# A change to a kernel

A Trainium2 kernel in raw Bass. Each change is traced through the code before it is run; then its result is given, and at the end why.

## The inputs

From the reference program:

~~~python
kernel_name = 'mk_lm_tower_d2_tok_ids2048_r4_cb4768'
~~~

The reference program's inputs, by name, type and shape:

~~~text
x: int32 [16, 128]
L0_tok_weight: float32 [32000, 512]
L0_tok_extra: float32 [4, 512]
L0_attn_ln1_g: float32 [512]
L0_attn_ln1_b: float32 [512]
L0_attn_ln2_g: float32 [512]
L0_attn_ln2_b: float32 [512]
L0_attn_wq: float32 [512, 512]
L0_attn_bq: float32 [512]
L0_attn_wkv: float32 [512, 64]
L0_attn_bkv: float32 [64]
L0_attn_wo: float32 [512, 512]
L0_attn_bo: float32 [512]
L0_attn_wfc: float32 [512, 2048]
L0_attn_bfc: float32 [2048]
L0_attn_wproj: float32 [2048, 512]
L0_attn_bproj: float32 [512]
L0_ffn_Wg: float32 [16, 512]
L0_ffn_W1: float32 [16, 352, 512]
L0_ffn_W3: float32 [16, 352, 512]
L0_ffn_W2: float32 [16, 512, 352]
L0_ffn_Ws1: float32 [704, 512]
L0_ffn_Ws3: float32 [704, 512]
L0_ffn_Ws2: float32 [512, 704]
L1_attn_Wq: bfloat16 [512, 512]
L1_attn_bq: bfloat16 [512]
L1_attn_Wk: bfloat16 [512, 512]
L1_attn_bk: bfloat16 [512]
L1_attn_Wv: bfloat16 [512, 512]
L1_attn_bv: bfloat16 [512]
L1_attn_Wo: bfloat16 [512, 512]
L1_attn_bo: bfloat16 [512]
L1_ffn_Wg1: float32 [8, 512]
L1_ffn_Wg2: float32 [8, 8]
L1_ffn_Wup: float32 [8, 256, 512]
L1_ffn_bup: float32 [8, 256]
L1_ffn_Wdown: float32 [8, 512, 256]
L1_ffn_bdown: float32 [8, 512]
~~~

## The kernel

This version passes the check below. Parts that the changes do not touch are left out, as marked.

~~~python
from contextlib import ExitStack, contextmanager
import concourse.bass as bass
from concourse import mybir
from concourse.alu_op_type import AluOpType as ALU
ACT = mybir.ActivationFunctionType
AX = mybir.AxisListType
F32 = mybir.dt.float32
F32R = mybir.dt.float32r
BF16 = mybir.dt.bfloat16
I32 = mybir.dt.int32
U32 = mybir.dt.uint32
P = 128
D = 512
KC = D // P
TILES = 16
GT = 4
GROUPS = TILES // GT
GN = GT * P
TOKENS = TILES * P
EPS = 1e-5
OVER_FIRST = 31996
HEADS, HD = 16, 32
QUADS = 4
UH = 8
UNITS = 2 * GT
ATT0_SCALE = HD ** -0.5
# ... lines 27 to 32 stand in the diff
        self.engine, self.semaphore = engine, semaphore
        self.before, self.inside, self.turns = 0, 0, 0
    def note(self, instruction):
        instruction.then_inc(self.semaphore, 1)
        self.inside += 1
    def value(self):
        return self.turns + (self.before + self.inside)
    def settle(self, passed=None):
        self.engine.wait_ge(self.semaphore, self.value())
        if passed is not None:
            self.engine.sem_inc(passed, 1)
    @contextmanager
    def loop(self, count, each):
        self.before, self.inside = self.before + self.inside, 0
        with self.engine.Fori(0, count) as i:
            self.turns = i * each
            yield i
        assert self.inside == each, (self.inside, each)
        self.before, self.inside, self.turns = self.before + count * each, 0, 0
def wait_alone(engine, semaphore, value, passed):
    engine.wait_ge(semaphore, value)
    engine.sem_inc(passed, 1)
class Norm:
    def __init__(self, k, name):
# ... lines 57 to 62 left out
        self.passed = k.sem(f"{name}_passed")
def norm_vector(v, steps, norm, turn, source, target):
    for j in range(GT):
        steps.note(v.bn_stats(norm.stats[:, j, :], source(j)))
    steps.settle(norm.passed)
    for j in range(GT):
        steps.note(v.bn_aggr(norm.mv[:, j, :], norm.stats[:, j, :]))
    steps.settle()
    v.tensor_scalar(norm.veps[:, :], norm.mv[:, :, 1], EPS, None, ALU.add).then_inc(norm.veps_ready, 1)
    v.wait_ge(norm.rstd_ready, turn + 1)
    for j in range(GT):
        last = v.tensor_scalar(target(j), source(j), norm.mv[:, j, 0:1], norm.rstd[:, j:j + 1],
                               ALU.subtract, ALU.mult)
    return last
def norm_gpsimd(pool, k, norm, turn):
    pool.wait_ge(norm.veps_ready, turn + 1)
    pool.tensor_tensor(norm.rstd[:, :], norm.veps[:, :], k.minus_half[:, :], ALU.pow)\
        .then_inc(norm.rstd_ready, 1)
class Core:
# ... lines 82 to 84 left out
    def sb(self, name, shape, dt=F32):
        return self.scope.enter_context(self.nc.sbuf_tensor(name, shape, dt))
    def ps(self, name, shape, dt=F32):
        return self.scope.enter_context(self.nc.psum_tensor(name, shape, dt))
    def sem(self, name):
        semaphore = self.nc.alloc_semaphore(name=name)
        self.semaphores.append(semaphore)
        return semaphore
# ... lines 93 to 101 left out
def row_chunks(w):
    return w.rearrange("(c p) n -> p c n", p=P)
def constants(k):
    k.ident = k.sb("ident", [P, P])
# ... lines 106 to 108 left out
    with k.nc.Block() as block:
        @block.gpsimd
        def _(pool):
            pool.memset(k.ident[:, :], 0.0).then_inc(made, 1)
# ... lines 113 to 119 left out
def attention_first(k, d):
# ... lines 121 to 125 left out
    ln_g = k.sb("ln1_g", [P, KC])
    ln_b = k.sb("ln1_b", [P, KC])
# ... lines 128 to 137 left out
    aT = k.sb("aT", [P, KC, GN])
# ... lines 139 to 150 left out
    ps_a = ps_s[:, :, :, :].rearrange("p a b c -> p (a b c)")
    ids_in = k.sem("ids_in")
    weights_in = k.sem("att0_weights_in")
# ... lines 154 to 157 left out
    x0_ready, a_ready = k.sem("x0_ready"), k.sem("a_ready")
    residual_ready = k.sem("residual_ready")
    t_ready, aT_ready = k.sem("att0_t_ready"), k.sem("aT_ready")
# ... lines 161 to 166 left out
    with k.nc.Block() as block:
        @block.sync
        def _(sp):
            sp.dma_start(ids[:, :], d["ids"]).then_inc(ids_in, 16)
            for dst, src in ((wq, row_chunks(d["wq"])), (wk4, row_chunks(d["wk4"])), (wv, row_chunks(d["wv"])),
                             (wo, row_chunks(d["wo"]))):
                sp.dma_start(dst[:, :, :], src).then_inc(weights_in, 16)
            for dst, src in ((ln_g, d["ln1_g"]), (ln_b, d["ln1_b"]), (bq, d["bq"]), (bk4, d["bk4"]),
                             (bv_rows, d["bv"].to_broadcast([P, HD])), (bo_rows, d["bo"].to_broadcast([P, D]))):
                sp.dma_start(dst[:, :], src).then_inc(weights_in, 16)
        WEIGHTS = 16 * 10
        @block.gpsimd
        def _(pool):
# ... lines 180 to 182 left out
            pool.affine_select(out=mask[:, :], in_=mask[:, :], compare_op=ALU.is_ge, fill=MASKED, base=0,
                               pattern=[[0, GN // P], [-1, P]], channel_multiplier=1).then_inc(mask_made, 1)
# ... lines 185 to 190 left out
            def group(g):
                norm_gpsimd(pool, k, norm0, g)
                norm_gpsimd(pool, k, norm1, g)
                wait_alone(pool, a_ready, g + 1, pool_passed)
                for j in range(GT):
                    t = x[:, bass.ds(g * GT + j, 1), :].rearrange("p a n -> p (a n)")
                    last = pool.tensor_tensor(t, t, bo_rows[:, :], ALU.add)
                last.then_inc(residual_ready, 1)
            pool.wait_ge(weights_in, WEIGHTS)
# ... lines 200 to 202 left out
        def _(v):
            v.sem_inc(x1_done, FIRST)
            v.sem_inc(shifted, FIRST)
            steps = Steps(v, dve)
            v.wait_ge(ids_in, 16)
            v.tensor_scalar(over[:, :], ids[:, :], OVER_FIRST, 0, ALU.subtract, ALU.max).then_inc(over_ready, 1)
# ... lines 209 to 215 left out
            def tile(buf, g, j):
                return buf[:, bass.ds(g * GT + j, 1), :].rearrange("p a n -> p (a n)")
            def normalise(g, first):
                steps.note(norm_vector(v, steps, norm0, g, lambda j: tile(h, g, j), lambda j: tile(x, g, j)))
                steps.settle(norm0.passed)
                if not first:
                    wait_alone(v, t_ready, g * KC, norm1.passed)
                norm_vector(v, steps, norm1, g, lambda j: tile(x, g, j), lambda j: a[:, j, :])\
                    .then_inc(a_ready, 1)
            def shift(g, u):
# ... lines 226 to 229 left out
                v.tensor_tensor(prob[:, u % 2, :, :], s, top[:, u % 2, :, :].to_broadcast([P, UH, P]),
                                ALU.subtract).then_inc(shifted, 1)
            def divide(g, u):
# ... lines 233 to 237 left out
                half = u % 2
# ... lines 239 to 242 left out
            def residual(g, b):
                v.wait_ge(wo_ready, g * GT + (b + 1))
                v.tensor_tensor(tile(x, g, b), ps_m[1][:, :], tile(x, g, b), ALU.add).then_inc(x1_done, 1)
            def group(g, last):
                if not last:
                    normalise(g + 1, False)
                v.wait_ge(v_mm, g + 1)
                v.tensor_tensor(vals[:, :, 0:HD], ps_m[1][:, 0:GT * HD].rearrange("p (t n) -> p t n", t=GT),
                                bv_rows[:, :].rearrange("p (t n) -> p t n", t=1).to_broadcast([P, GT, HD]),
                                ALU.add).then_inc(v_done, 1)
                v.wait_ge(residual_ready, g + 1)
                shift(g, 0)
                shift(g, 1)
                for u in range(UNITS):
                    if u + 2 < UNITS:
                        shift(g, u + 2)
                    if u % 2 == 0 and u >= 2:
                        residual(g, u // 2 - 1)
                    divide(g, u)
                residual(g, GT - 1)
            v.wait_ge(weights_in, WEIGHTS)
# ... lines 264 to 269 left out
        def _(act):
            act.sem_inc(ot_done, FIRST)
            act.wait_ge(weights_in, WEIGHTS)
            def turn(g):
                for c in range(KC):
                    act.wait_ge(t_ready, g * KC + (c + 1))
                    act.activation(aT[:, c, :], ps_a[:, c * GN:(c + 1) * GN], ACT.Identity,
                                   bias=ln_b[:, c:c + 1], scale=ln_g[:, c:c + 1]).then_inc(aT_ready, 1)
            def group(g, last):
                for c in range(KC + 1):
                    act.wait_ge(qk_mm, g * (KC + 1) + (c + 1))
                    out, bias = (qT[:, c, :], bq[:, c:c + 1]) if c < KC else (kT[:, :], bk4[:, :])
                    act.activation(out, ps_m[c % 2][:, :], ACT.Identity, bias=bias).then_inc(qk_done, 1)
# ... lines 283 to 288 left out
                def turned_heads(b):
                    act.wait_ge(ot_ready, g * GT + (b + 1))
                    act.copy(oT[:, :, :], ps_m[0][:, :].rearrange("p (c n) -> p c n", c=KC)).then_inc(ot_done, 1)
                exponent(0)
                exponent(1)
                for u in range(UNITS):
                    act.wait_ge(pt_ready, g * UNITS + (u + 1))
                    act.copy(probT[:, u % 2, :, :], ps_t[:, :, :]).then_inc(pt_done, 1)
# ... lines 297 to 306 left out
        def _(pe):
            def turn(g, first):
                pe.wait_ge(a_ready, g + 1)
                if not first:
                    pe.wait_ge(shifted, FIRST + (g - 1) * UNITS)
                for c in range(KC):
                    for j in range(GT):
                        last = pe.transpose(ps_a[:, c * GN + j * P:c * GN + (j + 1) * P],
                                            a[:, j, c * P:(c + 1) * P], k.ident[:, :])
                    last.then_inc(t_ready, 1)
            def project(g):
                pe.wait_ge(aT_ready, (g + 1) * KC)
# ... lines 319 to 366 left out
            def turn_heads(g, b):
                pe.wait_ge(o_done, g * UNITS + 2 * (b + 1))
                for c in range(KC):
                    last = pe.transpose(ps_m[0][:, c * P:(c + 1) * P], o[:, b % 2, c * P:(c + 1) * P], k.ident[:, :])
# ... lines 371 to 376 left out
            def group(g, last):
                project(g)
                if not last:
                    turn(g + 1, False)
                    pe.wait_ge(aT_ready, (g + 2) * KC)
                pe.wait_ge(qk_done, (g + 1) * (KC + 1))
                scores(g, 0)
                scores(g, 1)
                for u in range(UNITS):
                    turn_probs(g, u)
                    even = u % 2 == 0 and u >= 2
                    if even:
                        turn_heads(g, u // 2 - 1)
                    if u + 2 < UNITS:
                        scores(g, u + 2)
                    if even:
                        output(g, u // 2 - 1)
                    weigh(g, u)
                turn_heads(g, GT - 1)
                output(g, GT - 1)
            pe.wait_ge(mask_made, 3)
            pe.wait_ge(weights_in, WEIGHTS)
            turn(0, True)
# ... lines 400 to 441 stand in the diff
                    steps.note(pool.tensor_tensor(tile(h, g, j), tile(h, g, j), tile(x, g, j), ALU.add))
                steps.settle(norm.passed)
                for j in range(GT):
                    steps.note(pool.tensor_tensor(tile(h, g, j), tile(h, g, j), bproj_rows[:, :], ALU.add))
                steps.settle()
# ... lines 447 to 522 stand in the diff
        @block.sync
        def _(sp):
            sp.dma_start(d["out"].rearrange("t p n -> p t n"), k.h[:, :, :]).then_inc(out_sent, 16)
            sp.wait_ge(out_sent, 16)
BLOCK = 2 * P
E0, TOP0, SETS0, SET_TOP0 = 16, 4, 4, 2
MID0, SHARED = 352, 704
E1, TOP1, MID1 = 8, 2, 256
def chunks(n):
    return [(c, min(P, n - c)) for c in range(0, n, P)]
class Routing:
    def __init__(self, k, name, experts, top):
        self.name, self.experts, self.top = name, experts, top
        self.blocks = (TOKENS * top + experts * (BLOCK - 1)) // BLOCK
# ... lines 537 to 543 left out
        self.rows = nc.dram_tensor(f"{name}_rows", (TOKENS, D), F32).ap()
# ... lines 545 to 554 left out
        self.before = k.sb(f"{n}_before", [P, TILES, e])
# ... lines 556 to 559 left out
        self.first = k.sb(f"{n}_first", [P, 1, e])
# ... lines 561 to 592 left out
def routing_vector(v, steps, r, w, iota=True):
# ... lines 594 to 605 left out
    v.sem_inc(w.any_ready, 1)
# ... lines 607 to 612 left out
def routing_slots(v, steps, r, w, ps_rank, ps_sum):
# ... lines 614 to 631 left out
    for i in range(1, e):
        steps.settle()
        steps.note(v.tensor_tensor(w.end[:, i:i + 1], w.end[:, i - 1:i], w.blocks[:, i:i + 1], ALU.add))
    steps.settle()
    steps.note(v.tensor_tensor(w.first[:, 0, :], w.end[:, :], w.blocks[:, :], ALU.subtract))
# ... lines 637 to 639 left out
    steps.note(v.tensor_tensor(w.place[:, :, :], rank, w.before[:, :, :], ALU.add))
    steps.settle()
    steps.note(v.tensor_scalar(w.first[:, 0, :], w.first[:, 0, :], float(BLOCK), None, ALU.mult))
    steps.note(v.tensor_reduce(w.expertf[:, :], w.past[:, :, :], AX.X, ALU.add))
    steps.settle()
    steps.note(v.tensor_tensor(w.place[:, :, :], w.place[:, :, :], w.first[:, :, :].to_broadcast([P, TILES, e]),
                               ALU.add))
    steps.note(v.tensor_scalar(r.expert[:, :], w.expertf[:, :], float(e - 1), None, ALU.min))
    for c in range(r.top):
        steps.settle()
        steps.note(v.tensor_tensor(w.product[:, :, :], w.place[:, :, :], w.chosen[:, c, :, :], ALU.mult))
        steps.settle()
        steps.note(v.tensor_reduce(w.slotf[:, :, c], w.product[:, :, :], AX.X, ALU.add))
    steps.settle()
    v.tensor_copy(r.slot[:, :, :], w.slotf[:, :, :]).then_inc(w.slot_ready, 1)
def routing_scatter(pool, r, w):
    pool.wait_ge(w.map_zeroed, 16)
    pool.wait_ge(w.slot_ready, 1)
    for t in range(TILES):
        for c in range(r.top):
            pool.indirect_dma_start(r.map, bass.IndirectOffsetOnAxis(ap=r.slot[:, t, c:c + 1].bitcast(U32), axis=0),
# ... lines 661 to 667 stand in the diff
    width = 2 * mid if gated else mid
    parts = KC + nm
    turns = (nb - 1) // 2
    spare = k.x[:, :, :].rearrange("p t n -> p (t n)")
    up = [spare[:, i * KC * width:(i + 1) * KC * width].rearrange("p (c n) -> p c n", c=KC) for i in range(2)]
    down = [k.sb(f"{n}_down{i}", [P, nm, D]) for i in range(2)]
    two = lambda name, shape: [k.sb(f"{n}_{name}{part}", shape, F32R) for part in ("", "_rest")]
    up_parts = [two(f"up_part{i}", [P, KC, width]) for i in range(2)]
    down_parts = [two(f"down_part{i}", [P, nm, D]) for i in range(2)]
    if not gated:
        up_bias = [k.sb(f"{n}_up_bias{i}", [P, nm]) for i in range(2)]
        down_bias = [k.sb(f"{n}_down_bias{i}", [P, D]) for i in range(2)]
# ... lines 680 to 686 left out
    ps_t = [k.ps(f"{n}_ps_t{i}", [P, 2, BLOCK]) for i in range(2)]
    ps_u = [k.ps(f"{n}_ps_u{i}", [P, 2, BLOCK]) for i in range(3)]
    ps_d = [k.ps(f"{n}_ps_d{i}", [P, D]) for i in range(2)]
    pair = lambda s: [k.sem(f"{n}_{s}{i}") for i in range(2)]
    up_in, rows_in, y_out = pair("up_in"), pair("rows_in"), pair("y_out")
    pick_ready, cut, cut_rest = pair("pick_ready"), pair("cut"), pair("cut_rest")
    turned, down_mm, y_ready, y1_ready = pair("turned"), pair("down_mm"), pair("y_ready"), pair("y1_ready")
    rows_cut, rows_rest = k.sem(f"{n}_rows_cut"), k.sem(f"{n}_rows_rest")
    up_mm, act_done, hid_made = k.sem(f"{n}_up_mm"), k.sem(f"{n}_act_done"), k.sem(f"{n}_hid_made")
    hid_cut, hid_rest = k.sem(f"{n}_hid_cut"), k.sem(f"{n}_hid_rest")
    LOADS = 16 * (2 if gated else 4)
    def piece(q, s):
        if s < KC:
            return up[q][:, s, :], up_parts[q][0][:, s, :], up_parts[q][1][:, s, :]
        return (down[q][:, s - KC, :], down_parts[q][0][:, s - KC, :], down_parts[q][1][:, s - KC, :])
# ... lines 702 to 709 left out
    with k.nc.Block() as block:
        @block.sync
        def _(sp):
            def load(i, q, last):
                e = sp.value_load(r.expert[0:1, bass.ds(2 * i + q, 1)], min_val=0, max_val=r.experts - 1)
                sp.wait_ge(cut_rest[q], FIRST + i * parts)
# ... lines 716 to 732 left out
        def _(pool):
            def gather(i, q, last):
                wait_alone(pool, turned[q], FIRST + i, k.passed_pool)
                pool.tensor_copy(pick[q][:, :], r.token[:, bass.ds(4 * i + 2 * q, 2)]).then_inc(pick_ready[q], 1)
# ... lines 737 to 742 left out
        def _(act):
            for s in (y_ready if gated else [hid_made]) + y_out:
                act.sem_inc(s, FIRST)
            def cut_weights(i, q, some):
                for s in some:
                    if s == 0:
                        act.wait_ge(up_in[q], LOADS * (i + 1))
                        act.wait_ge(down_mm[q], FIRST + i)
                    came, part, rest = piece(q, s)
                    act.copy(part, came).then_inc(cut[q], 1)
            def cut_rows(i, q):
                act.wait_ge(turned[q], FIRST + i + 1)
                for half in range(2):
                    act.copy(rowsT[0][:, 2 * half:2 * half + 2, :], ps_t[half][:, :, :]).then_inc(rows_cut, 1)
            def hidden(i, q, m):
# ... lines 758 to 761 left out
                else:
                    act.activation(hid[0:size, m, :], ps_u[m][0:size, 0, :], ACT.Silu,
                                   bias=up_bias[q][0:size, m:m + 1]).then_inc(hid_made, 1)
            def cut_hidden(i, q, m):
                size = mids[m][1]
                act.wait_ge(hid_made, FIRST + (2 * i + q) * nm + (m + 1))
                act.copy(hidT[0][0:size, m, :], hid[0:size, m, :]).then_inc(hid_cut, 1)
            def step(i, q, last):
                then = following(i, q)
                if not last:
                    cut_weights(*then, (0,))
                for m in range(nm):
                    hidden(i, q, m)
                    if not last and m < nm - 1:
                        cut_weights(*then, (m + 1,))
                    cut_hidden(i, q, m)
                if not last:
                    cut_rows(*then)
                    cut_weights(*then, range(nm, parts))
                act.wait_ge(y_out[q], FIRST + 16 * i)
                act.wait_ge(down_mm[q], FIRST + i + 1)
                if gated:
                    act.copy(y[q][:, 0, :], ps_d[0][:, :]).then_inc(y_ready[q], 1)
                act.wait_ge(y_ready[q], FIRST + i + 1)
                act.wait_ge(y1_ready[q], FIRST + i + 1)
                act.dma_start(r.result[bass.ds((2 * i + q) * BLOCK, BLOCK), :]
                              .rearrange("(j p) n -> p j n", p=P), y[q][:, :, :]).then_inc(y_out[q], 16)
# ... lines 789 to 792 left out
        def _(v):
            for s in ([hid_made] if gated else y_ready) + y1_ready + cut_rest:
                v.sem_inc(s, FIRST)
            def rest_of_weights(i, q, some):
                for s in some:
                    came, part, rest = piece(q, s)
                    v.wait_ge(cut[q], i * parts + (s + 1))
                    v.tensor_tensor(rest, came, part, ALU.subtract).then_inc(cut_rest[q], 1)
            def rest_of_rows(i, q):
                for half in range(2):
                    two_chunks = slice(2 * half, 2 * half + 2)
                    v.wait_ge(rows_cut, 2 * (2 * i + q) + (half + 1))
                    v.tensor_tensor(rowsT[1][:, two_chunks, :], ps_t[half][:, :, :], rowsT[0][:, two_chunks, :],
                                    ALU.subtract).then_inc(rows_rest, 1)
# ... lines 807 to 811 left out
            def rest_of_hidden(i, q, m):
                size = mids[m][1]
                v.wait_ge(hid_cut, (2 * i + q) * nm + (m + 1))
                v.tensor_tensor(hidT[1][0:size, m, :], hid[0:size, m, :], hidT[0][0:size, m, :], ALU.subtract)\
                    .then_inc(hid_rest, 1)
            def step(i, q, last):
# ... lines 818 to 842 left out
        def _(pe):
            for s in down_mm + turned:
                pe.sem_inc(s, FIRST)
            def turn(i, q):
                pe.wait_ge(rows_in[q], 32 * (i + 1))
                for c in range(KC):
                    for j in range(2):
                        last = pe.transpose(ps_t[c // 2][:, c % 2, j * P:(j + 1) * P],
                                            rows[q][:, j, c * P:(c + 1) * P], k.ident[:, :])
                last.then_inc(turned[q], 1)
            def step(i, q, last):
# ... lines 854 to 856 left out
                for m, (c, size) in enumerate(mids):
                    for side in range(2 if gated else 1):
                        first = side * mid + c
                        for a in range(KC):
                            for p, (w, x) in enumerate(PASSES):
                                mm = pe.matmul(ps_u[m][0:size, side, :], up_parts[q][w][:, a, first:first + size],
# ... lines 863 to 874 left out
                for j in range(2):
                    for m, (c, size) in enumerate(mids):
                        if j == 0:
                            pe.wait_ge(hid_rest, (2 * i + q) * nm + (m + 1))
                        for p, (w, x) in enumerate(PASSES):
                            mm = pe.matmul(ps_d[j][:, :], hidT[x][0:size, m, j * P:(j + 1) * P],
# ... lines 881 to 915 left out
def mixture_first_route(k, d):
# ... lines 917 to 923 left out
    norm = Norm(k, "norm3")
    a = k.sb("m0_a", [P, GT, D])
    aT = k.x[:, :, :].rearrange("p (c g) n -> p c (g n)", c=KC)
# ... lines 927 to 939 left out
    ps_a = [k.ps(f"m0_ps_a{i}", [P, 2, GN]) for i in range(2)]
# ... lines 941 to 943 left out
    weights_in, dve = k.sem("m0_weights_in"), k.sem("m0_dve")
    a_ready, rows_out = k.sem("m0_a_ready"), k.sem("m0_rows_out")
    t_ready, aT_ready = k.sem("m0_t_ready"), k.sem("m0_aT_ready")
# ... lines 947 to 950 left out
    WEIGHTS = 16 * 4
    with k.nc.Block() as block:
# ... lines 953 to 1070 left out
        def _(pe):
# ... lines 1072 to 1092 left out
            def shared(g):
# ... lines 1094 to 1100 left out
                for j in range(GT):
                    pe.wait_ge(added, FIRST + g * GT + max(j - 1, 0))
                    for m, (c, size) in enumerate(mids):
                        if j == 0:
                            pe.wait_ge(hid_ready, FIRST + g * nm + (m + 1))
                        mm = pe.matmul(ps_d[j % 2][:, :], hidT[0:size, m, j * P:(j + 1) * P], ws2[0:size, m, :],
# ... lines 1107 to 1122 left out
def attention_second(k, d):
    h = k.h
    raw = {n: k.sb(f"raw_{n}", [P, KC, D], BF16) for n in "qkvo"}
# ... lines 1126 to 1129 left out
    norm = Norm(k, "norm4")
    a = k.sb("a2_a", [P, GT, D])
    aT, aT_rest = k.sb("a2_aT", [P, KC, GN], F32R), k.sb("a2_aT_rest", [P, KC, GN], F32R)
# ... lines 1133 to 1142 left out
    ps_a = [k.ps(f"a2_ps_a{i}", [P, GN]) for i in range(4)]
    ps_m = [k.ps(f"a2_ps_m{i}", [P, GN]) for i in range(4)]
    weights_in, cast = k.sem("a2_weights_in"), k.sem("a2_cast")
    dve = k.sem("a2_dve")
    a_ready, t_ready, aT_ready = k.sem("a2_a_ready"), k.sem("a2_t_ready"), k.sem("a2_aT_ready")
# ... lines 1148 to 1156 left out
    with k.nc.Block() as block:
# ... lines 1158 to 1164 left out
        WEIGHTS = 16 * 8
# ... lines 1166 to 1170 left out
        def _(v):
# ... lines 1172 to 1177 left out
            def normalise(g, first):
                if not first:
                    wait_alone(v, t_ready, g * KC, norm.passed)
                norm_vector(v, steps, norm, g, lambda j: tile_of(h, g, j), lambda j: a[:, j, :]).then_inc(a_ready, 1)
# ... lines 1182 to 1214 left out
            def group(g, last):
                if not last:
                    normalise(g + 1, False)
                for j in range(GT):
                    v.wait_ge(v_mm, g * GT + (j + 1))
                    v.tensor_tensor(vals[:, j, :], ps_m[j][:, :], bv16[:, :], ALU.add).then_inc(v_added, 1)
                if not last:
                    turn_rest(g + 1)
                shift(g, 0)
                shift(g, 1)
                for b in range(GT):
                    if b >= 1:
                        heads_rest(g, b - 1)
                    divide(g, b)
                    if b + 2 < GT:
                        shift(g, b + 2)
                    if b >= 1:
                        residual(g, b - 1)
                heads_rest(g, GT - 1)
                residual(g, GT - 1)
# ... lines 1235 to 1241 left out
        def _(act):
# ... lines 1243 to 1250 left out
            def turn(g):
                for c in range(KC):
                    act.wait_ge(t_ready, g * KC + (c + 1))
                    act.copy(aT[:, c, :], ps_a[c][:, :]).then_inc(aT_ready, 1)
            def group(g, last):
                for c in range(QK):
                    act.wait_ge(qk_mm, g * QK + (c + 1))
                    out, bias = (qT, bias_q) if c < KC else (kT, bias_k)
# ... lines 1259 to 1289 left out
        def _(pe):
            def turn(g, first):
                pe.wait_ge(a_ready, g + 1)
                if not first:
                    pe.wait_ge(shifted, FIRST + (g - 1) * GT)
                    pe.wait_ge(pt_done, FIRST + (g - 1) * GT)
                for c in range(KC):
                    for j in range(GT):
                        last = pe.transpose(ps_a[c][:, j * P:(j + 1) * P], a[:, j, c * P:(c + 1) * P], k.ident[:, :])
                    last.then_inc(t_ready, 1)
            def project(g):
# ... lines 1301 to 1306 left out
                for c in range(QK):
# ... lines 1308 to 1310 left out
                    for i in range(KC):
                        for part in (aT, aT_rest):
                            mm = pe.matmul(ps_m[c % 4][:, :], w[:, i, (c % KC) * P:(c % KC + 1) * P], part[:, i, :],
                                           start=(i == 0 and part is aT), stop=(i == KC - 1 and part is aT_rest))
                    mm.then_inc(qk_mm, 1)
                for j in range(GT):
                    pe.wait_ge(qk_done, g * QK + (KC + 1 + j))
                    for i in range(KC):
                        for part in (aT, aT_rest):
                            mm = pe.matmul(ps_m[j][:, :], part[:, i, j * P:(j + 1) * P], wt["v"][:, i, :],
                                           start=(i == 0 and part is aT), stop=(i == KC - 1 and part is aT_rest))
                    mm.then_inc(v_mm, 1)
            def scores(g, b):
                if b >= 2:
                    pe.wait_ge(shifted, FIRST + g * GT + (b - 1))
                for hh in range(HEADS2):
                    for c in range(HC2):
                        mm = pe.matmul(ps_a[b % 2][:, hh * P:(hh + 1) * P], qT[:, HC2 * hh + c, b * P:(b + 1) * P],
# ... lines 1329 to 1340 left out
            def weigh(g, b):
# ... lines 1342 to 1344 left out
                for hh in range(HEADS2):
                    mm = pe.matmul(ps_m[0][:, hh * HC2 * P:(hh + 1) * HC2 * P], probT[:, b % 2, hh, :],
                                   vals[:, b, hh * HC2 * P:(hh + 1) * HC2 * P], start=True, stop=True)
                mm.then_inc(pv_ready, 1)
            def output(g, b):
# ... lines 1350 to 1352 left out
                for part in (oT, oT_rest):
                    for c in range(KC):
                        mm = pe.matmul(ps_m[2][:, :], part[:, c, :], wt["o"][:, c, :],
                                       start=(c == 0 and part is oT), stop=(c == KC - 1 and part is oT_rest))
                mm.then_inc(wo_ready, 1)
            def group(g, last):
                project(g)
                if not last:
                    turn(g + 1, False)
                    pe.wait_ge(aT_rest_ready, (g + 2) * KC)
                pe.wait_ge(qk_done, (g + 1) * QK)
                scores(g, 0)
                scores(g, 1)
                for b in range(GT + 1):
                    if b < GT:
                        turn_probs(g, b)
                    if b + 2 < GT:
                        scores(g, b + 2)
                    if b >= 1:
                        turn_heads(g, b - 1)
                    if b < GT:
                        weigh(g, b)
                    if b >= 1:
                        output(g, b - 1)
# ... lines 1377 to 1381 left out
def mixture_second_route(k, d):
# ... lines 1383 to 1386 left out
    norm = Norm(k, "norm5")
    a = k.sb("m1_a", [P, GT, D])
    aT = k.sb("m1_aT", [P, KC, GN])
# ... lines 1390 to 1392 left out
    ps_a = [k.ps(f"m1_ps_a{i}", [P, GN]) for i in range(4)]
    ps_r = k.ps("m1_ps_r", [P, GN])
    ps_q = k.ps("m1_ps_q", [P, GN])
    weights_in, dve = k.sem("m1_weights_in"), k.sem("m1_dve")
    a_ready, rows_out = k.sem("m1_a_ready"), k.sem("m1_rows_out")
    t_ready, aT_ready = k.sem("m1_t_ready"), k.sem("m1_aT_ready")
    rt_mm, rt_out, r_mm, r_out = k.sem("m1_rt_mm"), k.sem("m1_rt_out"), k.sem("m1_r_mm"), k.sem("m1_r_out")
    gap_ready, exp_ready = k.sem("m1_gap_ready"), k.sem("m1_exp_ready")
    with k.nc.Block() as block:
        @block.sync
        def _(sp):
            sp.sem_inc(rows_out, FIRST)
            sp.dma_start(wg1[:, :, :], row_chunks(d["wg1"])).then_inc(weights_in, 16)
            sp.dma_start(wg2[:, :], d["wg2"]).then_inc(weights_in, 16)
            with sp.Fori(0, GROUPS) as g:
                sp.wait_ge(a_ready, g + 1)
# ... lines 1409 to 1418 left out
        def _(v):
            steps = Steps(v, dve)
            with steps.loop(GROUPS, 2 * GT) as g:
                wait_alone(v, t_ready, FIRST + g * KC, norm.passed)
                wait_alone(v, rows_out, FIRST + 16 * g, norm.passed)
                norm_vector(v, steps, norm, g, lambda j: tile_of(h, g, j), lambda j: a[:, j, :])\
                    .then_inc(a_ready, 1)
# ... lines 1426 to 1431 left out
            v.tensor_tensor(gap[:, :, :], r.best[:, :, 1:2], r.best[:, :, 0:1], ALU.subtract).then_inc(gap_ready, 1)
# ... lines 1433 to 1447 left out
        def _(act):
            act.sem_inc(aT_ready, FIRST)
            act.sem_inc(r_out, FIRST)
            with act.Fori(0, GROUPS) as g:
                for c in range(KC):
                    act.wait_ge(t_ready, FIRST + g * KC + (c + 1))
                    act.copy(aT[:, c, :], ps_a[c][:, :]).then_inc(aT_ready, 1)
# ... lines 1455 to 1462 left out
        def _(pe):
            pe.sem_inc(t_ready, FIRST)
            pe.wait_ge(weights_in, 32)
            with pe.Fori(0, GROUPS) as g:
                pe.wait_ge(a_ready, g + 1)
                pe.wait_ge(aT_ready, FIRST + g * KC)
                for c in range(KC):
                    for j in range(GT):
                        last = pe.transpose(ps_a[c][:, j * P:(j + 1) * P], a[:, j, c * P:(c + 1) * P], k.ident[:, :])
                    last.then_inc(t_ready, 1)
                wait_alone(pe, aT_ready, FIRST + (g + 1) * KC, k.passed_pe)
                for c in range(KC):
                    mm = pe.matmul(ps_r[0:E1, :], wg1[:, c, :], aT[:, c, :], start=(c == 0), stop=(c == KC - 1))
                mm.then_inc(rt_mm, 1)
                wait_alone(pe, rt_out, g + 1, k.passed_pe)
                wait_alone(pe, r_out, FIRST + g, k.passed_pe)
                for j in range(GT):
                    mm = pe.matmul(ps_q[:, j * E1:(j + 1) * E1], tanhT[:, j * P:(j + 1) * P], wg2[:, :],
                                   start=True, stop=True)
                mm.then_inc(r_mm, 1)
# ... lines 1483 to 1491 left out
def program(nc, d, stages=9):
    with ExitStack() as whole:
# ... lines 1494 to 1501 left out
        for n, stage in enumerate(STAGES):
# ... lines 1503 to 1507 left out
          attention_second, mixture_second_route, mixture_second_experts, mixture_second_combine]
def columns(a):
    import numpy as np
    return np.ascontiguousarray(np.reshape(a, (-1, P)).T)
def layouts(inputs):
    import numpy as np
    i = {n: np.asarray(a) for n, a in inputs.items()}
    wkv, bkv = i["L0_attn_wkv"], i["L0_attn_bkv"]
    a = {
        "ids": columns(i["x"].reshape(-1)), "tok": i["L0_tok_weight"], "extra": i["L0_tok_extra"],
        "wq": i["L0_attn_wq"], "wk4": np.tile(wkv[:, :HD], (1, QUADS)), "wv": wkv[:, HD:], "wo": i["L0_attn_wo"],
        "ln1_g": columns(i["L0_attn_ln1_g"]), "ln1_b": columns(i["L0_attn_ln1_b"]),
# ... lines 1520 to 1526 stand in the diff
        e, m, _ = w.shape
        return w.transpose(0, 2, 1).reshape(e, KC, P, m).transpose(0, 2, 1, 3)
    def downs(w):
        e, o, m = w.shape
        pad = -m % P
        w = np.concatenate([w.transpose(0, 2, 1), np.zeros((e, pad, o), w.dtype)], 1)
        return w.reshape(e, -1, P, o).transpose(0, 2, 1, 3).reshape(e, P, -1)
    a |= {
        "wg": i["L0_ffn_Wg"].T, "ws1": i["L0_ffn_Ws1"].T, "ws3": i["L0_ffn_Ws3"].T, "ws2": i["L0_ffn_Ws2"].T,
        "m0_up": np.concatenate([ups(i["L0_ffn_W1"]), ups(i["L0_ffn_W3"])], 3).reshape(E0, P, -1),
        "m0_down": downs(i["L0_ffn_W2"]),
    }
    for n in "qkvo":
        a["w2" + n] = i["L1_attn_W" + n].T
    a |= {
        "b2q": columns(i["L1_attn_bq"]), "b2k": columns(i["L1_attn_bk"]),
        "b2v": i["L1_attn_bv"].reshape(1, D), "b2o": i["L1_attn_bo"].reshape(1, D),
        "wg1": i["L1_ffn_Wg1"].T, "wg2": i["L1_ffn_Wg2"].T,
        "m1_up": ups(i["L1_ffn_Wup"]).reshape(E1, P, -1), "m1_down": downs(i["L1_ffn_Wdown"]),
        "m1_up_bias": i["L1_ffn_bup"].reshape(E1, -1, P).transpose(0, 2, 1), "m1_down_bias": i["L1_ffn_bdown"],
    }
    return {n: np.ascontiguousarray(b) for n, b in a.items()}
# ... lines 1549 to 1559 left out
~~~

## The check

Each version is built for the chip and then run in the instruction-level simulator with its race detector on. The run must end, and the outputs must be finite and agree with the reference within bounds. A version can fail by a data race, a semaphore race, a deadlock, NaN or inf, wrong values, a read of memory that it has not written, or a refusal by the build. The simulator fills memory that was never written with NaN and refuses most reads of bytes that still belong to an earlier tile. The race detector takes semaphore waits and drains, with what follows from them, as order. Queue order serves between TensorE's matmuls and transposes, except in the row-tile case below; on another engine it does not order a compute instruction's write after an earlier compute instruction's read, whatever the distance. It also counts as data races, when nothing orders them, two engines on one PSUM bank and 32-partition quadrant, reads included; two matmuls from different row tiles of one tiling mode into one bank and quadrant; and two Pool instructions in which different Q7 cores both read or both write the same 16 partitions, the cores being counted from each operand's start partition. A wait on an engine's compute instruction covers its earlier compute instructions. Most reads of SBUF or PSUM bytes last written under another tensor's name are refused, padding included.

## Change 1, to the kernel above

~~~diff
--- before.py
+++ after.py
@@ -27,6 +27,8 @@
 MASKED = -1e30
 INTER = 2048
 IC = INTER // P
+SC = 2
+SLICES = IC // SC
 FIRST = 1
 class Steps:
     def __init__(self, engine, semaphore):
@@ -400,42 +402,73 @@
             with pe.Fori(0, GROUPS - 1) as g:
                 group(g, False)
             group(GROUPS - 1, True)
+PASSES = ((0, 0), (0, 1), (1, 0))
 def feed_forward(k, d):
     h, x = k.h, k.x
-    wfc = k.sb("wfc", [P, KC, INTER])
-    wproj = k.sb("wproj", [P, IC, D])
+    half = SC * P * KC
+    raw = [k.sb(f"ff_raw{i}", [P, 2 * half]) for i in range(2)]
+    parts = [[k.sb(f"ff_part{i}{part}", [P, 2 * half], F32R) for part in ("", "_rest")] for i in range(2)]
     ln_g = k.sb("ln2_g", [P, KC])
     ln_b = k.sb("ln2_b", [P, KC])
     bfc = k.sb("bfc", [P, IC])
     bproj_rows = k.sb("bproj_rows", [P, D])
     norm = Norm(k, "norm2")
     a = k.sb("ff_a", [P, GT, D])
-    aT = k.sb("ff_aT", [P, KC, GN])
-    gT = k.sb("gT", [P, IC, GN])
-    ps_a = [k.ps(f"ff_ps_a{c}", [P, GN]) for c in range(KC)]
-    ps_f = [k.ps(f"ps_f{i}", [P, GN]) for i in range(2)]
+    aT = [k.sb(f"ff_aT{part}", [P, KC, TOKENS], F32R) for part in ("", "_rest")]
+    gT = [[k.sb(f"gT{i}{part}", [P, SC, GN], F32R) for part in ("", "_rest")] for i in range(2)]
+    bias = [k.sb(f"ff_bias{i}", [P, SC]) for i in range(2)]
+    ps_a = [k.ps(f"ff_ps_a{c}", [P, GN]) for c in range(2)]
+    ps_f = [[k.ps(f"ps_f{i}{c}", [P, GN]) for c in range(SC)] for i in range(2)]
     ps_p = [k.ps(f"ps_p{i}", [P, D]) for i in range(2)]
-    weights_in, proj_in = k.sem("ff_weights_in"), k.sem("proj_in")
+    consts_in, raw_in = k.sem("ff_consts_in"), [k.sem(f"ff_raw_in{i}") for i in range(2)]
     dve = k.sem("ff_dve")
-    a_ready, t_ready, aT_ready = k.sem("ff_a_ready"), k.sem("ff_t_ready"), k.sem("ff_aT_ready")
-    fc_mm, gelu_done = k.sem("fc_mm"), k.sem("gelu_done")
+    a_ready, t_ready = k.sem("ff_a_ready"), k.sem("ff_t_ready")
+    aT_made, aT_cut, aT_rest = k.sem("ff_aT_made"), k.sem("ff_aT_cut"), k.sem("ff_aT_rest")
+    cut, cut_rest, bias_ready = k.sem("ff_cut"), k.sem("ff_cut_rest"), k.sem("ff_bias_ready")
+    fc_mm, gelu_done, hid_cut, hid_rest = k.sem("fc_mm"), k.sem("gelu_done"), k.sem("ff_hid_cut"), k.sem("ff_hid_rest")
     proj_mm, h_done = k.sem("proj_mm"), k.sem("ff_h_done")
     pool_own, summed = k.sem("ff_pool"), k.sem("ff_summed")
+    CONSTS = 16 * 4
+    WAVE = 2 * GROUPS
+    CUT_AT = 1
+    def fc_weights(q, w, i, c):
+        first = i * SC * P + c * P
+        return parts[q][w][:, first:first + P]
+    def proj_weights(q, w, c):
+        return parts[q][w][:, half + c * D:half + (c + 1) * D]
+    def waves(engine, step):
+        for m in range(CUT_AT + GROUPS):
+            step(0, m, True)
+        with engine.Fori(1, SLICES // 2) as i:
+            for m in range(CUT_AT - GROUPS, CUT_AT + GROUPS):
+                step(i, m, False)
+        for m in range(CUT_AT - GROUPS, 0):
+            step(SLICES // 2, m, False)
+    def cuts(i, m):
+        if m == CUT_AT:
+            return 2 * i + 1, 1
+        if m == CUT_AT - GROUPS and not isinstance(i, int):
+            return 2 * i, 0
+        return None
+    def tile(buf, g, j):
+        return buf[:, bass.ds(g * GT + j, 1), :].rearrange("p a n -> p (a n)")
     with k.nc.Block() as block:
         @block.sync
         def _(sp):
+            for i in range(2):
+                sp.dma_start(raw[i][:, :], d["ff"][i, :, :]).then_inc(raw_in[i], 16)
             for dst, src in ((ln_g, d["ln2_g"]), (ln_b, d["ln2_b"]), (bfc, d["bfc"]),
                              (bproj_rows, d["bproj"].to_broadcast([P, D]))):
-                sp.dma_start(dst[:, :], src).then_inc(weights_in, 16)
-            sp.dma_start(wfc[:, :, :], row_chunks(d["wfc"])).then_inc(weights_in, 16)
-            sp.dma_start(wproj[:, :, :], row_chunks(d["wproj"])).then_inc(proj_in, 16)
-        WEIGHTS = 16 * 5
-        def tile(buf, g, j):
-            return buf[:, bass.ds(g * GT + j, 1), :].rearrange("p a n -> p (a n)")
+                sp.dma_start(dst[:, :], src).then_inc(consts_in, 16)
+            with sp.Fori(1, SLICES // 2) as i:
+                for q in range(2):
+                    sp.wait_ge(cut_rest, 4 * i - 2 + 2 * q)
+                    sp.dma_start(raw[q][:, :], d["ff"][bass.ds(2 * i + q, 1), :, :].rearrange("a p n -> (a p) n"))\
+                        .then_inc(raw_in[q], 16)
         @block.gpsimd
         def _(pool):
             steps = Steps(pool, pool_own)
-            pool.wait_ge(weights_in, WEIGHTS)
+            pool.wait_ge(consts_in, CONSTS)
             with steps.loop(GROUPS, 2 * GT) as g:
                 norm_gpsimd(pool, k, norm, g)
                 for j in range(GT):
@@ -447,76 +480,143 @@
                 pool.sem_inc(summed, 1)
         @block.vector
         def _(v):
-            v.sem_inc(h_done, FIRST)
             steps = Steps(v, dve)
-            def normalise(g, first):
-                if not first:
-                    wait_alone(v, t_ready, g * KC, norm.passed)
-                norm_vector(v, steps, norm, g, lambda j: tile(x, g, j), lambda j: a[:, j, :]).then_inc(a_ready, 1)
-            def group(g, last):
-                if not last:
-                    normalise(g + 1, False)
-                v.wait_ge(summed, g + 1)
+            def normalise(g):
+                if g > 0:
+                    v.wait_ge(t_ready, g * KC)
+                norm_vector(v, steps, norm, g, lambda j: x[:, g * GT + j, :], lambda j: a[:, j, :])\
+                    .then_inc(a_ready, 1)
+            def rest_of_turned(g, some):
+                for c in some:
+                    v.wait_ge(aT_cut, g * KC + (c + 1))
+                    v.tensor_tensor(aT[1][:, c, g * GN:(g + 1) * GN], ps_a[c % 2][:, :],
+                                    aT[0][:, c, g * GN:(g + 1) * GN], ALU.subtract).then_inc(aT_rest, 1)
+            def rest_of_weights(e, q):
+                for s in range(2):
+                    v.wait_ge(cut, 2 * e + (s + 1))
+                    at = slice(s * half, (s + 1) * half)
+                    v.tensor_tensor(parts[q][1][:, at], raw[q][:, at], parts[q][0][:, at], ALU.subtract)\
+                        .then_inc(cut_rest, 1)
+            def rest_of_hidden(n, m):
+                for c in range(SC):
+                    v.wait_ge(hid_cut, n * SC + (c + 1))
+                    v.tensor_tensor(gT[m % 2][1][:, c, :], ps_f[m % 2][c][:, :], gT[m % 2][0][:, c, :],
+                                    ALU.subtract).then_inc(hid_rest, 1)
+            def accumulate(n, m):
                 for j in range(GT):
-                    v.wait_ge(proj_mm, g * GT + (j + 1))
-                    v.tensor_tensor(tile(h, g, j), ps_p[j % 2][:, :], tile(h, g, j), ALU.add).then_inc(h_done, 1)
-            normalise(0, True)
-            with steps.loop(GROUPS - 1, 2 * GT) as g:
-                group(g, False)
-            group(GROUPS - 1, True)
+                    v.wait_ge(proj_mm, n * GT + (j + 1))
+                    t = h[:, (m % GROUPS) * GT + j, :]
+                    v.tensor_tensor(t, ps_p[j % 2][:, :], t, ALU.add).then_inc(h_done, 1)
+            def step(i, m, first):
+                n = i * WAVE + m
+                prepare = first and m < GROUPS - 1
+                if prepare:
+                    normalise(m + 1)
+                rest_of_hidden(n, m)
+                if prepare:
+                    rest_of_turned(m + 1, (0, 1))
+                if not first or m > 0:
+                    if first and m <= GROUPS:
+                        v.wait_ge(summed, m)
+                    accumulate(n - 1, m - 1)
+                if prepare:
+                    rest_of_turned(m + 1, (2, 3))
+                if cuts(i, m):
+                    rest_of_weights(*cuts(i, m))
+            normalise(0)
+            rest_of_weights(0, 0)
+            rest_of_turned(0, range(KC))
+            waves(v, step)
+            accumulate(SLICES * GROUPS - 1, -1)
         @block.scalar
         def _(act):
-            def turn(g):
+            def turned(g):
                 for c in range(KC):
                     act.wait_ge(t_ready, g * KC + (c + 1))
-                    act.activation(aT[:, c, :], ps_a[c][:, :], ACT.Identity, bias=ln_b[:, c:c + 1],
-                                   scale=ln_g[:, c:c + 1]).then_inc(aT_ready, 1)
-            def group(g, last):
-                for c in range(IC):
-                    act.wait_ge(fc_mm, g * IC + (c + 1))
-                    act.activation(gT[:, c, :], ps_f[c % 2][:, :], ACT.Gelu_apprx_tanh, bias=bfc[:, c:c + 1])\
+                    act.activation(ps_a[c % 2][:, :], ps_a[c % 2][:, :], ACT.Identity, bias=ln_b[:, c:c + 1],
+                                   scale=ln_g[:, c:c + 1]).then_inc(aT_made, 1)
+                    act.wait_ge(aT_made, g * KC + (c + 1))
+                    act.copy(aT[0][:, c, g * GN:(g + 1) * GN], ps_a[c % 2][:, :]).then_inc(aT_cut, 1)
+            def cut_weights(e, q, i, first):
+                act.wait_ge(raw_in[q], 16 * (i + 1))
+                if not first:
+                    act.wait_ge(proj_mm, (e - 1) * GROUPS * GT)
+                for s in range(2):
+                    at = slice(s * half, (s + 1) * half)
+                    act.copy(parts[q][0][:, at], raw[q][:, at]).then_inc(cut, 1)
+                act.copy(bias[q][:, :], bfc[:, bass.ds(e * SC, SC)]).then_inc(bias_ready, 1)
+            def step(i, m, first):
+                n = i * WAVE + m
+                if m % GROUPS == 0:
+                    act.wait_ge(bias_ready, 2 * i + m // GROUPS + 1)
+                if not first or m >= 2:
+                    act.wait_ge(proj_mm, (n - 1) * GT)
+                for c in range(SC):
+                    f = ps_f[m % 2][c][:, :]
+                    act.wait_ge(fc_mm, n * SC + (c + 1))
+                    act.activation(f, f, ACT.Gelu_apprx_tanh, bias=bias[m // GROUPS % 2][:, c:c + 1])\
                         .then_inc(gelu_done, 1)
-                if not last:
-                    turn(g + 1)
-            act.wait_ge(weights_in, WEIGHTS)
-            turn(0)
-            with act.Fori(0, GROUPS - 1) as g:
-                group(g, False)
-            group(GROUPS - 1, True)
+                    act.wait_ge(gelu_done, n * SC + (c + 1))
+                    act.copy(gT[m % 2][0][:, c, :], f).then_inc(hid_cut, 1)
+                if first and m < GROUPS - 1:
+                    turned(m + 1)
+                if cuts(i, m):
+                    cut_weights(*cuts(i, m), i, first)
+            cut_weights(0, 0, 0, True)
+            act.wait_ge(consts_in, CONSTS)
+            turned(0)
+            waves(act, step)
         @block.tensor
         def _(pe):
-            def turn(g):
-                pe.wait_ge(a_ready, g + 1)
-                pe.wait_ge(aT_ready, g * KC)
-                for c in range(KC):
+            def turn(g, some):
+                for c in some:
+                    if g * KC + c >= 2:
+                        pe.wait_ge(aT_rest, g * KC + c - 1)
                     for j in range(GT):
-                        last = pe.transpose(ps_a[c][:, j * P:(j + 1) * P], a[:, j, c * P:(c + 1) * P], k.ident[:, :])
+                        last = pe.transpose(ps_a[c % 2][:, j * P:(j + 1) * P], a[:, j, c * P:(c + 1) * P],
+                                            k.ident[:, :])
                     last.then_inc(t_ready, 1)
-            def group(g, last):
-                pe.wait_ge(aT_ready, (g + 1) * KC)
-                for c in range(IC):
-                    if c >= 2:
-                        pe.wait_ge(gelu_done, g * IC + (c - 1))
-                    for i in range(KC):
-                        mm = pe.matmul(ps_f[c % 2][:, :], wfc[:, i, c * P:(c + 1) * P], aT[:, i, :],
-                                       start=(i == 0), stop=(i == KC - 1))
+            def up(i, m, first):
+                n, g, q = i * WAVE + m, m % GROUPS, m // GROUPS % 2
+                if first and m < GROUPS:
+                    pe.wait_ge(aT_rest, (m + 1) * KC)
+                if g == 0:
+                    pe.wait_ge(cut_rest, 2 * (2 * i + m // GROUPS) + 2)
+                if not first or m >= 2:
+                    pe.wait_ge(hid_rest, (n - 1) * SC)
+                for c in range(SC):
+                    for a_ in range(KC):
+                        for p, (w, t) in enumerate(PASSES):
+                            mm = pe.matmul(ps_f[m % 2][c][:, :], fc_weights(q, w, a_, c),
+                                           aT[t][:, a_, g * GN:(g + 1) * GN], start=(a_ == 0 and p == 0),
+                                           stop=(a_ == KC - 1 and p == len(PASSES) - 1))
                     mm.then_inc(fc_mm, 1)
-                if not last:
-                    turn(g + 1)
+            def down(n, m):
+                q = m // GROUPS % 2
+                pe.wait_ge(hid_rest, (n + 1) * SC)
                 for j in range(GT):
-                    pe.wait_ge(h_done, FIRST + g * GT + max(j - 1, 0))
-                    for c in range(IC):
-                        if j == 0:
-                            pe.wait_ge(gelu_done, g * IC + (c + 1))
-                        mm = pe.matmul(ps_p[j % 2][:, :], gT[:, c, j * P:(j + 1) * P], wproj[:, c, :],
-                                       start=(c == 0), stop=(c == IC - 1))
+                    if not isinstance(n, int) or n * GT + j - 1 > 0:
+                        pe.wait_ge(h_done, n * GT + j - 1)
+                    for c in range(SC):
+                        for p, (t, w) in enumerate(PASSES):
+                            mm = pe.matmul(ps_p[j % 2][:, :], gT[m % 2][t][:, c, j * P:(j + 1) * P],
+                                           proj_weights(q, w, c), start=(c == 0 and p == 0),
+                                           stop=(c == SC - 1 and p == len(PASSES) - 1))
                     mm.then_inc(proj_mm, 1)
-            pe.wait_ge(weights_in, WEIGHTS)
-            turn(0)
-            pe.wait_ge(proj_in, 16)
-            with pe.Fori(0, GROUPS - 1) as g:
-                group(g, False)
-            group(GROUPS - 1, True)
+            def step(i, m, first):
+                up(i, m, first)
+                prepare = first and m < GROUPS - 1
+                if prepare:
+                    pe.wait_ge(a_ready, m + 2)
+                    turn(m + 1, (0, 1))
+                if not first or m > 0:
+                    down(i * WAVE + m - 1, m - 1)
+                if prepare:
+                    turn(m + 1, (2, 3))
+            pe.wait_ge(a_ready, 1)
+            turn(0, range(KC))
+            waves(pe, step)
+            down(SLICES * GROUPS - 1, -1)
 def write_output(k, d):
     out_sent = k.sem("out_sent")
     with k.nc.Block() as block:
@@ -661,7 +761,6 @@
                                     w.token_id[:, t:t + 1], None).then_inc(w.scattered, 16)
     pool.wait_ge(w.scattered, 16 * TILES * r.top)
     pool.dma_start(w.map[:, :], r.map.rearrange("(a b) n -> a (b n)", b=P)).then_inc(w.map_in, 16)
-PASSES = ((0, 0), (0, 1), (1, 0))
 def experts(k, d, r, mid, gated):
     n, nb, mids = r.name + "e", r.blocks, chunks(mid)
     nm = len(mids)
@@ -1520,7 +1619,11 @@
         "ln2_g": columns(i["L0_attn_ln2_g"]), "ln2_b": columns(i["L0_attn_ln2_b"]),
         "bq": columns(i["L0_attn_bq"]), "bk4": np.tile(bkv[:HD], QUADS).reshape(P, 1),
         "bv": bkv[HD:].reshape(1, HD), "bo": i["L0_attn_bo"].reshape(1, D),
-        "wfc": i["L0_attn_wfc"], "bfc": columns(i["L0_attn_bfc"]), "wproj": i["L0_attn_wproj"],
+        "ff": np.concatenate([i["L0_attn_wfc"].reshape(KC, P, SLICES, SC * P).transpose(2, 1, 0, 3)
+                              .reshape(SLICES, P, -1),
+                              i["L0_attn_wproj"].reshape(SLICES, SC, P, D).transpose(0, 2, 1, 3)
+                              .reshape(SLICES, P, -1)], 2),
+        "bfc": columns(i["L0_attn_bfc"]),
         "bproj": i["L0_attn_bproj"].reshape(1, D),
     }
     def ups(w):
~~~

### Trace

1. The diff, in order.
 - Constants: SC = 2, SLICES = 8.
 - PASSES moves ahead of `feed_forward`, with the same value.
 - `feed_forward` buffers: `raw`, `parts` (F32R), `aT` over all TOKENS, `gT`, `bias`, and PSUM `ps_a` x2, `ps_f` x4, `ps_p` x2.
 - Semaphores: `consts_in`, `raw_in[0..1]`, `aT_made/cut/rest`, `cut`, `cut_rest`, `bias_ready`, `hid_cut`, `hid_rest`.
 - Helpers: `waves`, `cuts`.
 - Bodies: SP loads, then the Vector, Scalar and Tensor bodies are rewritten. Pool only changes its wait to `consts_in`.
 - Host layout: "ff" replaces "wfc" and "wproj".

2. Space. `half` = 2·128·4 = 1024. Per partition: raw 16 KiB, parts 32, aT 64, gT 16, a 8, bproj 2, h and x 64, ident 0.5. The sum is 202.5 KiB, plus a few hundred bytes of small tensors, against about 208 KiB usable. Persistent tensors allocated in left-out lines cannot be added; nothing printed overflows. PSUM is 2 + 4 + 2 = 8 banks of 2 KiB, exactly full.

3. Layout. wfc becomes [slice, P, KC, 256], which `first = i * SC * P + c * P` matches. wproj becomes [slice, P, SC, D], which `half + c * D` matches. Column e·SC + c of `bfc` is the bias of that hidden chunk. The pieces agree.

4. Trips of `waves`. First m = 0..4 gives n = 0..4. The loop i = 1..3 with m = -3..4 gives 5..12, 13..20, 21..28. The tail i = 4, m = -3..-1 gives 29..31. That is 32 = 8 slices × 4 groups. For m = -3, `m // GROUPS % 2` = 1, the odd slice 2i-1, and m % 2 keeps the parity of n. `cuts` yields slice 1 at n = 1, slice 2 at n = 5, slice 3 at n = 9, up to slice 7 at n = 25; slice 0 is cut before the waves. All eight are cut once.

5. Are raw and parts overwritten early? SP for i = 1, q = 0 waits `cut_rest` 2, which is slice 0's two rest steps; q = 1 waits 4. The Vector engine waited on `cut` first, so the Scalar reads are covered as well. Cutting slice 2 waits `proj_mm` (2-1)·16 = 16, covering chunks 0..3, all of slice 0. The Tensor engine reaches down(3) in its step 4, before it needs slice 2. Both are ordered and free of a cycle.

6. PSUM handovers. up(n) waits `hid_rest` (n-1)·2, so chunk n-2's use of `ps_f[m % 2]` is over. down(n), j waits `h_done` 4n+j-1, covering the previous user of `ps_p[j % 2]`. `turn` waits `aT_rest` g·KC+c-1, covering c-2 in `ps_a`. Scalar writes a bank in place and waits on `aT_made` or `gelu_done` before copying; Vector reads only after `aT_cut` or `hid_cut`. No two engines meet in one bank.

7. gT and h. Scalar waits `proj_mm` (n-1)·4 before refilling `gT[m % 2]`, which covers down(n-2). `accumulate` for group m-1 waits `summed` m while m ≤ 4. The next use of an h tile follows a `proj_mm` count that descends from `h_done`. These accesses hold.

8. Start-up of the Vector and Tensor bodies. normalise(0) raises `a_ready` to 1, turn(0) fills two banks, Scalar `turned(0)` cuts them, then `rest_of_turned(0, ...)` releases the others. `rest_of_weights(0, 0)` before it needs `cut` 2, supplied by Scalar's first call. In step 0, normalise(1) waits `t_ready` 4, given by turn(0). No mutual wait appears.

9. Scalar start-up. The order is:
 `cut_weights(0, 0, 0, True)`
 `act.wait_ge(consts_in, CONSTS)`
 Inside that first call the only wait is `act.wait_ge(raw_in[q], 16 * (i + 1))`, i.e. `raw_in[0]` ≥ 16; `first` skips the `proj_mm` wait. After two copies of raw comes
 `act.copy(bias[q][:, :], bfc[:, bass.ds(e * SC, SC)])`.
 It reads `bfc` columns 0..1. Who writes them? The SP loop over `(ln_g, ...), (ln_b, ...), (bfc, ...)`, whose increment is on `consts_in`. The wait for that semaphore stands after the copy.

10. Does something else order that read? `raw_in[0]` is incremented only by the raw[0] load. The bfc load is issued later on the same queue, after raw[1], and the Trainium skill's DMA page says that transfers through one engine or queue are not ordered by it and that the completion semaphore is what orders them. The Scalar engine has waited on nothing from another engine that had seen `consts_in`. The block's start cannot help, since the DMA is issued inside the block. So the DMA write of `bfc` and the Scalar read are unordered.

11. How the race would show. raw[0] is 1 MiB, and the bfc load stands behind a second 1 MiB load, so the read may find unwritten bytes or bytes of an earlier tensor; that depends on timing. The unordered pair exists on every schedule. The second cut, for slice 1 at n = 1, reads `bfc` after the `consts_in` wait and is safe.

12. Other places. Rewriting `bias[0]` for slice 2 at n = 5 follows Scalar's own waits on `gelu_done` through n = 5, so the earlier readers are done. The mv rewrite in normalise(g) follows `t_ready`, which descends from the preceding `a_ready`.

13. Weighing. Loop counts, slot reuse and PSUM sharing close. One fault remains and it is met near the start of the feed-forward stage: the first bias copy reads `bfc` with no wait on its load. A data race is the forecast; a refused stale read or NaN would be the same fault seen by timing.

Verdict before the run: it fails with a data race (chance of passing: 4 in 100).

### Result

The version read memory that it had not written, or went out of bounds.

~~~text
RuntimeError: Attempt to read data for sbuf tensor bfc (id: 61) accessed memory that's potentially conflicting with
  - kT (line 88, 
~~~

## Trying a fix

Step 9 found it. The message names sbuf tensor `bfc` (id: 61), whose bytes may still belong to `kT` (line 88) and is cut there. The repair must put `consts_in` ≥ 64 before the first bias copy; the printed wait moves up. No other constant is read unguarded.

~~~diff
--- before.py
+++ after.py
@@ -563,6 +563,6 @@
                 if cuts(i, m):
                     cut_weights(*cuts(i, m), i, first)
+            act.wait_ge(consts_in, CONSTS)
             cut_weights(0, 0, 0, True)
-            act.wait_ge(consts_in, CONSTS)
             turned(0)
             waves(act, step)
~~~

All four loads on `consts_in` land before Scalar touches `bfc`, and these loads wait on no compute engine, so no cycle arises. Vector's `rest_of_weights(0, 0)` merely waits longer for `cut`. Counts and space stay as they were. The remaining risk is a fault that the early stop hid, such as in the later wave loop or its values; the recounted waits there close. Chance of passing: 90 in 100.

The patched version passed the check.

The run confirms that the missing wait was the fault and that no second fault that the check sees lay behind it; the patched version was not run on a chip. The patch cures the fault. It orders more than the rule asks: slice 0's two copies of `raw[0]` now wait for the constants too, though only the bias copy needs them. A wait placed directly before that copy, on the first call, would order that read without holding back the two copies; it was not run.

## Why change 1 failed

The deciding rule is the Trainium skill's, on its DMA page: only the full completion increment shows that a load's data has landed, so `raw_in[0]` says nothing of `bfc`. The old kernel waited for `weights_in` at `WEIGHTS`, which covered `bfc`, before any Scalar read. A chip could be harmed (not run): nothing there stops the read, so slice 0 could take stale bytes as its bias.

The trace in hindsight. Steps 9 and 10 found the exact pair, but step 13 and the verdict named the wrong first report. Step 11 rightly said "the read may find unwritten bytes or bytes of an earlier tensor; that depends on timing". Step 13 nevertheless forecast a data race and kept the refused stale read as the other form of the same fault.

The printed code favoured the refusal. The trigger is the completion of the first DMA, `raw[0]`; the needed load is the fifth, behind `raw[1]` of 128 × 2048 × 4 bytes = 1 MiB and two small loads. Between trigger and read stand only two Scalar copies of 1024 columns. The block's SBUF is reused from earlier stages, and the check refuses most reads of bytes last written under another name, this copy's read among them. This read, ahead of its producer, therefore meets that refusal at the read itself, likely before the later write could be paired with it.

The other counts hold on recounting: 202.5 KiB, 32 steps, eight cuts, the `proj_mm` wait of 16, and the PSUM handovers. The patched version left all of them as they were and passed.

To carry over. Every operand that a DMA loads needs, before its first read, a wait for the full count of its own load's semaphore, or an order after that load that follows from other semaphore waits or drains. Check this for each operand whenever a change splits a load semaphore, reorders loads or moves a read, as here into a helper called before the constants' wait. If the load is issued well after the one that releases the reader, a stale or unwritten read may be reported ahead of the race.
